# A change to a kernel

A Trainium2 kernel in raw Bass. Each change is traced through the code before it is run; then its result is given, and at the end why.

## The inputs

The reference program's inputs, by name, type and shape:

~~~text
x: float32 [64, 64, 512]
itok_B_0_6: int32 [64]
itok_B_1_198: int32 [64]
cond_1: float32 [64, 1]
itok_B_0_7: int32 [64]
L0_cond_W: float32 [512, 512]
L0_cond_A: float32 [8, 16, 512]
L0_cond_Bm: float32 [8, 512, 16]
L0_cond_scalings: float32 [8]
L1_cond_weights: float32 [200, 64, 64]
L2_cond_Wq: float32 [512, 512]
L2_cond_Wk: float32 [512, 512]
L2_cond_Wv: float32 [512, 512]
L2_cond_Wo: float32 [512, 512]
L3_cond_weights: float32 [8, 64, 64]
~~~

## The kernel

This version passes the check below. Parts that the changes do not touch are left out, as marked.

~~~python
import math
from contextlib import ExitStack
import concourse.bass as bass
from concourse import mybir
F32 = mybir.dt.float32
F32R = mybir.dt.float32r
I32 = mybir.dt.int32
ALU = mybir.AluOpType
ACT = mybir.ActivationFunctionType
AX = mybir.AxisListType
P = 128
SEQS, S, D = 64, 64, 512
NC = D // P
TILES = 2
PT = TILES * P
PAIRS = SEQS * S // PT
PSEQ = PT // S
SEQT = P // S
HEADS, HD = 16, 32
JG = P // HD
HG = 2
ADAPTERS, RANK = 8, 16
MASKED = -1.0e30
BETA_MAX = 4.0
BANK = 512
NW = 5
W0, WQ, WK, WV, WO = range(NW)
OUT, MIX, SC = (0, 1), (2, 3), (4, 5, 6, 7)
X1T, Q = SC[0:2], SC[2:4]
SQ = 32
BLOCKS = PT // SQ
DOWN = OUT[1]
def cond_resid_kernel(nc, x, idx0, idx1, cond, idx3, W, A, Bm, scal, w1, Wq, Wk, Wv, Wo, w3, out):
    x_v = x.rearrange("(i t b) s d -> i (b s) t d", t=TILES, b=SEQT)
    x_blocks = x.rearrange("(i q) (h j) (g n) -> i g j (q h) n", q=PSEQ, j=SQ, g=JG)
    out_v = out.rearrange("(i t b) s d -> i (b s) t d", t=TILES, b=SEQT)
    b_parts = nc.dram_tensor("b_parts", [2, ADAPTERS * RANK, D], F32, kind="Internal").ap()
    with ExitStack() as ctx:
        def sb(name, shape, dt=F32):
            return ctx.enter_context(nc.sbuf_tensor(name, shape, dt))
        def sem(name):
            return ctx.enter_context(nc.semaphore(name))
        ctx.enter_context(nc.allow_non_contiguous_dma(reason="a few small tables are loaded once"))
        ident = sb("ident", [P, P])
        own = sb("own", [P, S])
        zero = sb("zero", [P, TILES])
        mask = sb("mask", [P, S])
        block_mask = sb("block_mask", [P, P])
        idx0_row = sb("idx0_row", [1, SEQS], I32)
        scal_rows = sb("scal_rows", [P, 1])
        own_rows = sb("own_rows", [PSEQ * RANK, PSEQ])
        idx1_row = sb("idx1_row", [1, SEQS], I32)
        idx3_row = sb("idx3_row", [1, SEQS], I32)
        cond_all = sb("cond_all", [P, SEQS])
        beta = sb("beta", [P, SEQS])
        w_hi = sb("w_hi", [P, NW, NC, D], F32R)
        w_lo = sb("w_lo", [P, NW, NC, D], F32R)
        a_all = sb("a_all", [P, NC, 2, P], F32R)
        b_hi = sb("b_hi", [P, D], F32R)
        b_lo = sb("b_lo", [P, D], F32R)
        x_in = sb("x_in", [P, BLOCKS, P])
        xT = sb("xT", [P, NC, PT])
        xT_hi = sb("xT_hi", [P, NC, PT], F32R)
        xT_lo = sb("xT_lo", [P, NC, PT], F32R)
        a_sel = sb("a_sel", [P, NC, 2, PSEQ * RANK], F32R)
        b_sel = sb("b_sel", [3 * SEQT * RANK, TILES, D], F32R)
        xa_low = sb("xa_low", [PSEQ * RANK, PT])
        xa_sum = sb("xa_sum", [PSEQ * RANK, PT])
        xa = sb("xa", [PSEQ * RANK, PT])
        xa_hi = sb("xa_hi", [PSEQ * RANK, PT], F32R)
        xa_parts = sb("xa_parts", [3 * SEQT * RANK, TILES, P], F32R)
        x0 = sb("x0", [P, TILES, D])
        x1_both = sb("x1_both", [P, 2, TILES, D])
        x1 = x1_both[:, 0]
        x1_kept = x1_both[:, 1]
        x1T_hi = sb("x1T_hi", [P, NC, PT], F32R)
        x1T_lo = sb("x1T_lo", [P, NC, PT], F32R)
        qkT = sb("qkT", [P, 2, NC, PT])
        qT = qkT[:, 0]
        kT = qkT[:, 1]
        v = sb("v", [P, TILES, D])
        probs = sb("probs", [P, HG, HEADS * S])
        row_max = sb("row_max", [P, HG, HEADS])
        row_sum = sb("row_sum", [P, HG, HEADS])
        row_inv = sb("row_inv", [P, HG, HEADS])
        probsT = sb("probsT", [P, HG, HEADS * S])
        attnT_hi = sb("attnT_hi", [P, NC, PT], F32R)
        attnT_lo = sb("attnT_lo", [P, NC, PT], F32R)
        x2_y = sb("x2_y", [P, 2, TILES, D])
        x2 = x2_y[:, 0]
        y = x2_y[:, 1]
        x_first = x2_y[:, 1]
        w1_in = sb("w1_in", [P, TILES, S])
        w3_in = sb("w3_in", [P, TILES, S])
        w1_own = sb("w1_own", [P, TILES, S])
        w3_own = sb("w3_own", [P, TILES, S])
        a_nat = v[:, 0, :]
        b_nat = v[:, 1, :].rearrange("p (c n) -> p c n", c=NC)
        b_in = x0[:, 0, :]
        def as_stage(ap, pattern):
            return ap.rearrange(pattern, d=D)
        stage = {W0: as_stage(probsT[:], "p t (c d) -> p (t c) d"),
# ... lines 103 to 107 left out
        banks = ctx.enter_context(nc.psum_tensor("banks", [P, 8 * BANK], F32))
        bank = [banks[:, b * BANK:(b + 1) * BANK] for b in range(8)]
# ... lines 110 to 133 left out
        x1_mm = sem("x1_mm")
        x1T_mm = sem("x1T_mm")
        k_mm = sem("k_mm")
        q_mm = sem("q_mm")
# ... lines 138 to 146 left out
        xT_split = sem("xT_split")
        a_ready = sem("a_ready")
        xa_low_done = sem("xa_low_done")
        xa_summed = sem("xa_summed")
        xa_scaled = sem("xa_scaled")
        xa_hi_done = sem("xa_hi_done")
        xa_hi_placed = sem("xa_hi_placed")
        xa_lo_placed = sem("xa_lo_placed")
        x0_copied_act = sem("x0_copied_act")
        x0_copied_dve = sem("x0_copied_dve")
        x1_copied_act = sem("x1_copied_act")
        x1_copied_dve = sem("x1_copied_dve")
        x1_kept_done = sem("x1_kept_done")
        x1_hi_done = sem("x1_hi_done")
        x1_split = sem("x1_split")
        k_copied_act = sem("k_copied_act")
        k_copied_dve = sem("k_copied_dve")
        q_scaled = sem("q_scaled")
        v_copied = sem("v_copied")
        s_masked = sem("s_masked")
        s_max = sem("s_max")
        s_less_max = sem("s_less_max")
        exp_done = sem("exp_done")
        sum_done = sem("sum_done")
        inv_done = sem("inv_done")
# ... lines 172 to 176 left out
        attn_split = sem("attn_split")
        x2_added = sem("x2_added")
        y_copied_act = sem("y_copied_act")
        y_copied_dve = sem("y_copied_dve")
        w1_ready = sem("w1_ready")
        w3_ready = sem("w3_ready")
        GROUP_B, GROUP_A = 0, 1
        GROUPS_OF = {W0: range(2, 6), WK: range(6, 10), WQ: range(10, 14), WV: range(14, 18), WO: range(18, 22)}
        ring = [6, 7, 0, 6, 7, 4, 5, 0, 6, 7, 0, 6, 7, 0, 1, 0, 1, 0, 0, 0, 0, 0]
        GROUPS = len(ring)
        def bank_of_group(g):
            return bank[ring[g]]
        def heads(ap):
            return ap.rearrange("p (h k) -> p h k", k=S)
        def tok(t):
            return slice(t * P, (t + 1) * P)
        def half(b):
            return slice(b * 64, (b + 1) * 64)
        def key_columns(m, t, r):
            at = (m // 2 * TILES + t) * P + r * S
            return slice(at, at + S)
        def own_tokens(t, r):
            return slice(t * P + r * S, t * P + (r + 1) * S)
        def attn_of(ap, r):
            return ap.rearrange("p m (t b s) -> p b m t s", t=TILES, b=SEQT)[:, r]
        def attn_bank(r):
            return bank[OUT[r]].rearrange("p (m t s) -> p m t s", m=NC, t=TILES)
        def every_fourth(ap, c):
            return ap.rearrange("q (p c) -> q c p", c=NC)[:, c, :]
        def in_rows_of_b(ap):
            return ap.rearrange("q (p c) -> q c p", c=NC)
        def in_chunks(ap):
            return ap.rearrange("p (c n) -> p c n", n=P)
        def after(i, n):
            return not isinstance(i, int) or 0 <= i + n < PAIRS
        def out_banks(i):
            return OUT if after(i, 1) else MIX
        def last_attn(ap, t, r):
            return ap.rearrange("p m (t b s) -> p m t b s", t=TILES, b=SEQT)[:, :, t, r]
        def last_attn_bank(t, r):
            return bank[SC[TILES * t + r]][:, 0:PT].rearrange("p (m s) -> p m s", m=NC)
        HALF_D = D // 2
        block = ctx.enter_context(nc.Block())
        LAST_ALIKE = PAIRS - 4
        def in_steps(engine, step):
            step(0)
            with engine.Fori(1, LAST_ALIKE + 1) as i:
                step(i)
            for i in range(LAST_ALIKE + 1, PAIRS):
                step(i)
        @block.sync
        def _(sp):
            sp.sem_inc(y_stored, 1)
            def pair_indices(row, rows, i):
                return [sp.value_load(row[0:1, bass.ds(i * PSEQ + n, 1)], min_val=0, max_val=rows - 1)
                        for n in range(PSEQ)]
            def gather(dst, table, at, arrived, moved):
                for n in range(PSEQ):
                    t, b = divmod(n, SEQT)
                    sp.dma_start(dst[half(b ^ t if moved else b), t, :],
                                 table[bass.ds(at[n], 1), :, :].rearrange("a c e -> (a c) e")).then_inc(arrived, 16)
            def gather_b(at):
                for n in range(PSEQ):
                    t, b = divmod(n, SEQT)
                    for k, part in enumerate((0, 0, 1)):
                        row = (k * SEQT + b) * RANK
                        sp.dma_start(b_sel[row:row + RANK, t, :].bitcast(F32),
                                     b_parts[part, bass.ds(at[n] * RANK, RANK), :]).then_inc(b_loaded, 16)
            def load_x(i):
                for g in range(JG):
                    sp.dma_start(x_in[g * SQ:(g + 1) * SQ], x_blocks[i, g] if isinstance(i, int)
                                 else x_blocks[bass.ds(i, 1), g].rearrange("a j b n -> (a j) b n"))\
                        .then_inc(x_loaded, 16)
            def store_y(i):
                sp.wait_ge(y_copied_act, i + 1)
                sp.wait_ge(y_copied_dve, i + 1)
                sp.dma_start(out_v[i] if isinstance(i, int)
                             else out_v[bass.ds(i, 1)].rearrange("a p t d -> (a p) t d"), y).then_inc(y_stored, 16)
            sp.dma_start(idx0_row[:], idx0.rearrange("(a n) -> a n", a=1)).then_inc(idx0_loaded, 16)
            sp.dma_start(scal_rows[:], scal.unsqueeze(1).to_broadcast([ADAPTERS, RANK])).then_inc(scal_loaded, 16)
            sp.dma_start(a_nat, A.rearrange("n r d -> (n r) d")).then_inc(a_loaded, 16)
            sp.dma_start(idx1_row[:], idx1.rearrange("(a n) -> a n", a=1)).then_inc(w1_loaded, 16)
# ... lines 259 to 273 left out
            def gather_w1(i):
                at = pair_indices(idx1_row, w1.shape[0], i)
                sp.wait_ge(w1_ready, i)
                gather(w1_in, w1, at, w1_loaded, False)
            def turned_in(i):
                sp.wait_ge(x_turned, i - 1)
                load_x(i)
            def gather_own_b(i):
                at = pair_indices(idx0_row, ADAPTERS, i)
                sp.wait_ge(x0_mm, TILES * i)
                gather_b(at)
# ... lines 285 to 288 left out
            def step(i):
                if after(i, 2):
                    gather_own_b(i + 2)
                if after(i, -1):
                    store_y(i - 1)
                if after(i, 3):
                    turned_in(i + 3)
                if after(i, 1):
                    at3 = pair_indices(idx3_row, w3.shape[0], i + 1)
                    sp.wait_ge(w3_ready, i + 1)
                    gather(w3_in, w3, at3, w3_loaded, True)
                if after(i, 3):
                    gather_w1(i + 3)
# ... lines 302 to 309 left out
        def _(pe):
            def turn(g, pieces, ordered=None):
                earlier = [n for n in range(g) if ring[n] == ring[g]]
                if earlier:
                    pe.wait_ge(turned_lo, earlier[-1] + 1)
                to = in_chunks(bank_of_group(g)) if ordered is None else ordered(bank_of_group(g))
                turn_pieces(g, to, pieces, range(NC))
            def turn_pieces(g, to, pieces, which):
                for c in which:
                    last = nc.tensor.transpose(to[:, c, :], pieces[c], ident[:])
                if which[-1] == NC - 1:
                    last.then_inc(turned, 1)
            def pieces_of(k, dc):
                if k == W0:
                    return [every_fourth(stage[k][:, oc, :], dc) for oc in range(NC)]
                return [stage[k][:, oc, dc * P:(dc + 1) * P] for oc in range(NC)]
            def turn_part(k, dc):
                if dc == 0:
                    if k == W0:
                        pe.wait_ge(diag_added, 1)
                    else:
                        pe.wait_ge(w_loaded[k], 16)
                turn(GROUPS_OF[k][dc], pieces_of(k, dc))
            def turn_first_x():
                pe.wait_ge(x_first_loaded, 16)
                for t in range(TILES):
                    for c in range(NC):
                        last = nc.tensor.transpose(bank[SC[t]][:, c * P:(c + 1) * P],
                                                   every_fourth(x_first[:, t, :], c), ident[:])
                    last.then_inc(xT_mm, 1)
            def adapters_down(i):
                pe.wait_ge(a_ready, i + 1)
                pe.wait_ge(xT_split, i + 1)
                for c in range(NC):
                    for part in (xT_hi, xT_lo):
                        last = nc.tensor.matmul(bank[DOWN][:, 0:PT], a_sel[:, c, :, :].rearrange("p a n -> p (a n)"),
                                                part[:, c, :], start=(c == 0 and part is xT_hi),
                                                stop=(c == NC - 1 and part is xT_lo))
                last.then_inc(xa_mm, 1)
            def layer0_part(t, c):
                nc.tensor.matmul(bank[MIX[t]][:], xT_hi[:, c, tok(t)], w_hi[:, W0, c, :],
                                 start=(c == 0), stop=False)
                nc.tensor.matmul(bank[MIX[t]][:], xT_hi[:, c, tok(t)], w_lo[:, W0, c, :],
                                 start=False, stop=False)
                nc.tensor.matmul(bank[MIX[t]][:], xT_lo[:, c, tok(t)], w_hi[:, W0, c, :],
                                 start=False, stop=False)
            def layer0_dense():
                for t in range(TILES):
                    for c in range(NC):
                        layer0_part(t, c)
            def adapters_up(i):
                pe.wait_ge(b_loaded, 16 * 3 * PSEQ * (i + 1))
                pe.wait_ge(xa_hi_placed, i + 1)
                pe.wait_ge(xa_lo_placed, i + 1)
                for t in range(TILES):
                    nc.tensor.matmul(bank[MIX[t]][:], xa_parts[:, t, :], b_sel[:, t, :],
                                     start=False, stop=True).then_inc(x0_mm, 1)
            def mix(rows_of, w_own, out_banks, done):
                for t in range(TILES):
                    for r in range(SEQT):
                        nc.tensor.matmul(bank[out_banks[t]][half(r ^ t), :], w_own[half(r), t, :],
                                         rows_of[half(r), t, :], start=True, stop=True).then_inc(done, 1)
            def layer1_ready(i):
                pe.wait_ge(w1_ready, i + 1)
                pe.wait_ge(x0_copied_act, i + 1)
                pe.wait_ge(x0_copied_dve, i + 1)
            def layer1():
                mix(x0, w1_own, MIX, x1_mm)
            def turn_x1(i, t, pieces):
                for c in pieces:
                    last = nc.tensor.transpose(bank[X1T[t]][:, c * P:(c + 1) * P],
                                               x1[:, t, c * P:(c + 1) * P], ident[:])
                if pieces[-1] == NC - 1:
                    last.then_inc(x1T_mm, 1)
            def project_T(w, out_banks, m, split=None):
                out_ap = bank[out_banks[m // 2]][:, (m % 2) * PT:(m % 2 + 1) * PT]
                cols = slice(m * P, (m + 1) * P)
                for c in range(NC):
                    nc.tensor.matmul(out_ap, w_hi[:, w, c, cols], x1T_hi[:, c, :], start=(c == 0), stop=False)
                    nc.tensor.matmul(out_ap, w_lo[:, w, c, cols], x1T_hi[:, c, :], start=False, stop=False)
                if split is not None:
                    pe.wait_ge(x1_split, split)
                for c in range(NC):
                    last = nc.tensor.matmul(out_ap, w_hi[:, w, c, cols], x1T_lo[:, c, :], start=False,
                                            stop=(c == NC - 1))
                return last
            def key_part(i, m):
                last = project_T(WK, MIX, m, split=TILES * (i + 1) if m == 0 else None)
                if m % 2 == 1:
                    last.then_inc(k_mm, 1)
            def query_part(m):
                last = project_T(WQ, Q, m)
                if m % 2 == 1:
                    last.then_inc(q_mm, 1)
# ... lines 404 to 417 left out
            def scores(i):
# ... lines 419 to 430 left out
                last.then_inc(s_mm, 1)
            def turn_probs(i, g, pieces):
                for at in pieces:
                    n, c = divmod(at, NC)
                    last = nc.tensor.transpose(bank[SC[2 * g + n]][:, c * P:(c + 1) * P],
                                               probs[:, g, at * P:(at + 1) * P], ident[:])
                if pieces[-1] == 2 * NC - 1:
                    last.then_inc(pT_mm, 1)
            def pT_copied(i, groups):
                pe.wait_ge(pT_copied_act, HG * i + groups)
                pe.wait_ge(pT_copied_dve, HG * i + groups)
            def attend():
                for t in range(TILES):
                    for m in range(NC):
                        for r in range(SEQT):
                            for j in range(JG):
                                at = j % 2 * BANK + (m // 2 * TILES + t) * P + m % 2 * S
                                head = (JG * m + j) * HD
                                last = nc.tensor.matmul(
                                    attn_bank(r)[j * HD:(j + 1) * HD, m, t, :], v[half(r), t, head:head + HD],
                                    probsT[half(r), j // 2, at:at + S], start=True, stop=True)
                last.then_inc(av_mm, 1)
            def attend_last():
                for t in range(TILES):
                    for m in range(NC):
                        for r in range(SEQT):
                            for j in range(JG):
                                at = j % 2 * BANK + (m // 2 * TILES + t) * P + m % 2 * S
                                head = (JG * m + j) * HD
                                last = nc.tensor.matmul(
                                    last_attn_bank(t, r)[j * HD:(j + 1) * HD, m, :], v[half(r), t, head:head + HD],
                                    probsT[half(r), j // 2, at:at + S], start=True, stop=True)
                    last.then_inc(av_mm, 1)
# ... lines 464 to 481 left out
            def layer3_ready(i):
                pe.wait_ge(w3_ready, i + 1)
                pe.wait_ge(x2_added, TILES * (i + 1))
            def layer3(i):
                mix(x2, w3_own, out_banks(i), y_mm)
            def step(i):
                prev, nxt, nxt2 = after(i, -1), after(i, 1), after(i, 2)
                values(i)
                if prev:
                    for t in range(TILES):
                        layer2_out(i - 1, t)
                if nxt:
                    layer0_dense()
                    adapters_up(i + 1)
                if prev and nxt:
                    layer3_ready(i - 1)
                pe.wait_ge(probs_done[0], i + 1)
                turn_probs(i, 0, range(8))
                if prev and nxt:
                    layer3(i - 1)
                if nxt:
                    layer1_ready(i + 1)
                pe.wait_ge(probs_done[1], i + 1)
                turn_probs(i, 1, range(1))
                if nxt:
                    layer1()
                else:
                    layer3_ready(i - 1)
                turn_probs(i, 1, range(1, 8))
                if not nxt:
                    layer3(i - 1)
                    pT_copied(i, HG)
                    attend_last()
                    return
                pT_copied(i, 1)
                pe.wait_ge(x1_copied_act, i + 2)
                turn_x1(i + 1, 0, range(NC))
                pe.wait_ge(x1_copied_dve, i + 2)
                turn_x1(i + 1, 1, range(NC - 1))
                if prev:
                    pe.wait_ge(y_copied_act, i)
                    pe.wait_ge(y_copied_dve, i)
                else:
                    pe.wait_ge(v_copied, TILES)
                pT_copied(i, HG)
                turn_x1(i + 1, 1, range(NC - 1, NC))
                attend()
                pe.wait_ge(x1_hi_done, TILES * (i + 2))
                for m in range(NC):
                    key_part(i + 1, m)
                    if not prev and m > 1:
                        if m == 2:
                            pe.wait_ge(attn_split, SEQT)
                        turn_part(WO, m - 2)
                for m in range(NC):
                    query_part(m)
                    if not prev and m < 2:
                        turn_part(WO, m + 2)
                if nxt2:
                    pe.wait_ge(attn_split, SEQT * (i + 1))
                    adapters_down(i + 2)
                scores(i + 1)
# ... lines 544 to 558 left out
                    adapters_down(0)
                else:
                    turn_part(WK, c - 1)
            adapters_up(0)
            turn_part(WK, 3)
            pe.wait_ge(w_loaded[WQ], 16)
            pe.wait_ge(turned_lo, GROUPS_OF[WK][1] + 1)
            first_q = GROUPS_OF[WQ][0]
            turn_pieces(first_q, in_chunks(bank_of_group(first_q)), pieces_of(WQ, 0), range(NC - 1))
            layer1_ready(0)
            turn_pieces(first_q, in_chunks(bank_of_group(first_q)), pieces_of(WQ, 0), range(NC - 1, NC))
            layer1()
            for c in (1, 2):
                turn_part(WQ, c)
            pe.wait_ge(x1_copied_act, 1)
            turn_x1(0, 0, range(NC))
            pe.wait_ge(x1_copied_dve, 1)
            turn_x1(0, 1, range(NC))
            turn_part(WQ, 3)
            turn_part(WV, 0)
            pe.wait_ge(turned_lo, GROUPS_OF[WK][-1] + 1)
            pe.wait_ge(x1_hi_done, TILES)
            for m in range(NC):
                key_part(0, m)
                if m > 0:
                    turn_part(WV, m)
            pe.wait_ge(turned_lo, GROUPS_OF[WQ][-1] + 1)
            for m in range(NC):
                query_part(m)
            pe.wait_ge(turned_lo, GROUPS_OF[WV][-1] + 1)
            adapters_down(1)
            scores(0)
            in_steps(pe, step)
            for t in range(TILES):
                layer2_out(PAIRS - 1, t)
            pe.wait_ge(w3_ready, PAIRS)
            pe.wait_ge(x2_added, TILES * (PAIRS - 1) + 1)
            for r in range(SEQT):
                nc.tensor.matmul(bank[MIX[0]][half(r), :], w3_own[half(r), 0, :], x2[half(r), 0, :],
                                 start=True, stop=True).then_inc(y_mm, 1)
            pe.wait_ge(x2_added, TILES * PAIRS)
            pe.wait_ge(y_copied_act, PAIRS - 1)
            for n, to in enumerate((MIX[1], OUT[0])):
                for r in range(SEQT):
                    nc.tensor.matmul(bank[to][half(1 - r), 0:HALF_D], w3_own[half(r), 1, :],
                                     x2[half(r), 1, n * HALF_D:(n + 1) * HALF_D], start=True, stop=True)\
                        .then_inc(y_mm, 1)
        @block.scalar
        def _(act):
            def copy(dst, src):
                return nc.scalar.activation(dst, src, ACT.Copy)
            def load_w(k, matrix):
                act.dma_start(stage[k], matrix.rearrange("(c p) d -> p c d", p=P)).then_inc(w_loaded[k], 16)
# ... lines 612 to 615 left out
            def take_hi(g, dst, src=None):
                act.wait_ge(turned, g + 1)
                copy(dst, bank_of_group(g) if src is None else src).then_inc(turned_hi, 1)
            def x_hi(i):
                act.wait_ge(x_turned, i)
                if not (isinstance(i, int) and i == 1):
                    act.wait_ge(x0_mm, TILES * i)
                copy(xT_hi[:], xT[:]).then_inc(xT_hi_done, 1)
            def select_a(i):
                if not (isinstance(i, int) and i == 0):
                    act.wait_ge(xa_mm, i)
                for n in range(PSEQ):
                    at = act.value_load(idx0_row[0:1, bass.ds(i * PSEQ + n, 1)], min_val=0, max_val=ADAPTERS - 1)
                    last = copy(a_sel[:, :, :, n * RANK:(n + 1) * RANK], a_all[:, :, :, bass.ds(at * RANK, RANK)])
                last.then_inc(a_ready, 1)
            def xa_low_part(i):
                act.wait_ge(xa_mm, i + 1)
                copy(xa_low[:], bank[DOWN][half(1), 0:PT]).then_inc(xa_low_done, 1)
            def xa_hi_part(i):
                act.wait_ge(xa_scaled, i + 1)
                copy(xa_hi[:], xa[:]).then_inc(xa_hi_done, 1)
                act.wait_ge(xa_hi_done, i + 1)
                if not (isinstance(i, int) and i == 0):
                    act.wait_ge(x0_mm, TILES * i)
                n = SEQT * RANK
                for t in range(TILES):
                    for part in (0, 2):
                        last = copy(xa_parts[part * n:(part + 1) * n, t, :], xa_hi[t * n:(t + 1) * n, tok(t)])
                last.then_inc(xa_hi_placed, 1)
            def x0_copy(i):
                act.wait_ge(x0_mm, TILES * i + 1)
                copy(x0[:, 0, :], bank[MIX[0]]).then_inc(x0_copied_act, 1)
            def x1_copy(i):
                if not (isinstance(i, int) and i == 0):
                    act.wait_ge(x1_kept_done, i)
                act.wait_ge(x1_mm, TILES * SEQT * i + SEQT)
                copy(x1[:, 0, :], bank[MIX[0]]).then_inc(x1_copied_act, 1)
            def x1T_hi_part(i):
                for t in range(TILES):
                    act.wait_ge(x1T_mm, TILES * i + t + 1)
                    copy(x1T_hi[:, :, tok(t)], in_chunks(bank[X1T[t]])).then_inc(x1_hi_done, 1)
            def copy_k(i):
                act.wait_ge(k_mm, 2 * i + 1)
                copy(kT[:, 0:2, :], bank[MIX[0]].rearrange("p (m n) -> p m n", n=PT)).then_inc(k_copied_act, 1)
            def copy_v(i, t):
                act.wait_ge(v_mm, TILES * i + t + 1)
                copy(v[:, t, :], bank[OUT[t]]).then_inc(v_copied, 1)
            def exp(i, g):
                act.wait_ge(s_less_max, HG * i + g + 1)
                nc.scalar.activation(probs[:, g, :], probs[:, g, :], ACT.Exp).then_inc(exp_done, 1)
            def copy_pT(i, g):
                act.wait_ge(pT_mm, HG * i + g + 1)
                copy(probsT[:, g, 0:BANK], bank[SC[2 * g]]).then_inc(pT_copied_act, 1)
            def copy_y(i):
                act.wait_ge(y_stored, 1 + 16 * i)
                act.wait_ge(y_mm, TILES * SEQT * i + SEQT)
                copy(y[:, 0, :], bank[out_banks(i)[0]]).then_inc(y_copied_act, 1)
            def step(i):
                prev, nxt, nxt2 = after(i, -1), after(i, 1), after(i, 2)
                if nxt2:
                    select_a(i + 2)
                for g in range(HG):
                    copy_v(i, g)
                    exp(i, g)
                if nxt:
                    x0_copy(i + 1)
                copy_pT(i, 0)
                if prev:
                    copy_y(i - 1)
                if nxt:
                    x1_copy(i + 1)
                copy_pT(i, 1)
                if nxt:
                    x1T_hi_part(i + 1)
                if not nxt:
                    for t in range(TILES):
                        act.wait_ge(av_mm, i + t + 1)
                        copy(last_attn(attnT_hi[:], t, 0), last_attn_bank(t, 0)).then_inc(attn_hi_done_act, 1)
                    return
                act.wait_ge(av_mm, i + 1)
                copy(attn_of(attnT_hi[:], 0), attn_bank(0)).then_inc(attn_hi_done_act, 1)
                if nxt2:
                    x_hi(i + 2)
                if nxt:
                    if not prev:
                        take_hi(GROUPS_OF[WO][0], w_hi[:, WO, 0, :])
                    copy_k(i + 1)
                    if not prev:
                        for c in range(1, NC):
                            take_hi(GROUPS_OF[WO][c], w_hi[:, WO, c, :])
                    if nxt2:
                        xa_low_part(i + 2)
                        xa_hi_part(i + 2)
            def take_matrix(k):
                for c, g in enumerate(GROUPS_OF[k]):
                    take_hi(g, w_hi[:, k, c, :])
            for t in range(TILES):
                act.wait_ge(xT_mm, t + 1)
                copy(xT_hi[:, :, tok(t)], in_chunks(bank[SC[t]])).then_inc(first_hi_done, 1)
            load_w(WK, Wk)
            act.wait_ge(turned, GROUP_B + 1)
# ... lines 717 to 747 left out
            act.wait_ge(y_mm, TILES * SEQT * (PAIRS - 1) + SEQT)
            copy(y[:, 0, :], bank[MIX[0]]).then_inc(y_copied_act, 1)
            act.wait_ge(y_mm, TILES * SEQT * (PAIRS - 1) + 3 * SEQT)
            copy(y[:, 1, HALF_D:D], bank[OUT[0]][:, 0:HALF_D]).then_inc(y_copied_act, 1)
        @block.vector
        def _(dve):
            def copy(dst, src):
                return nc.vector.tensor_copy(dst, src)
            def rest(dst, whole, hi):
                return nc.vector.tensor_tensor(dst, whole, hi.bitcast(F32), ALU.subtract)
            def take_lo(g, dst, hi, src=None):
                dve.wait_ge(turned_hi, g + 1)
                rest(dst, bank_of_group(g) if src is None else src, hi).then_inc(turned_lo, 1)
            def turn_x(i):
                dve.wait_ge(x_loaded, 16 * JG * i)
                nc.vector.transpose(xT[:].rearrange("p c (b j) -> p b c j", j=SQ),
                                    x_in[:].rearrange("p b (e c) -> p b c e", c=NC)).then_inc(x_turned, 1)
            def x_lo(i):
                dve.wait_ge(xT_hi_done, i)
                rest(xT_lo[:], xT[:], xT_hi[:]).then_inc(xT_split, 1)
            def sum_xa(i):
                dve.wait_ge(xa_low_done, i + 1)
                nc.vector.tensor_tensor(xa_sum[:], bank[DOWN][half(0), 0:PT], xa_low[:], ALU.add)\
                    .then_inc(xa_summed, 1)
            def scale_xa(i):
                dve.wait_ge(xa_summed, i + 1)
                nc.vector.tensor_tensor(
                    xa[:].rearrange("p (b s) -> p b s", s=S), xa_sum[:].rearrange("p (b s) -> p b s", s=S),
                    own_rows[:].unsqueeze(2).to_broadcast([PSEQ * RANK, PSEQ, S]), ALU.mult).then_inc(xa_scaled, 1)
            def xa_lo_part(i):
                dve.wait_ge(xa_hi_done, i + 1)
                if not (isinstance(i, int) and i == 0):
                    dve.wait_ge(x0_mm, TILES * i)
                n = SEQT * RANK
                for t in range(TILES):
                    rows = slice(t * n, (t + 1) * n)
                    last = rest(xa_parts[n:2 * n, t, :], xa[rows, tok(t)], xa_hi[rows, tok(t)])
                last.then_inc(xa_lo_placed, 1)
            def x0_copy(i):
                dve.wait_ge(x0_mm, TILES * (i + 1))
                copy(x0[:, 1, :], bank[MIX[1]]).then_inc(x0_copied_dve, 1)
            def x1_copy(i):
                if not (isinstance(i, int) and i == 0):
                    dve.wait_ge(x1_kept_done, i)
                dve.wait_ge(x1_mm, TILES * SEQT * (i + 1))
                copy(x1[:, 1, :], bank[MIX[1]]).then_inc(x1_copied_dve, 1)
            def x1T_lo_part(i):
                for t in range(TILES):
                    dve.wait_ge(x1_hi_done, TILES * i + t + 1)
                    rest(x1T_lo[:, :, tok(t)], in_chunks(bank[X1T[t]]), x1T_hi[:, :, tok(t)]).then_inc(x1_split, 1)
            def copy_k(i):
                dve.wait_ge(k_mm, 2 * (i + 1))
                copy(kT[:, 2:4, :], bank[MIX[1]].rearrange("p (m n) -> p m n", n=PT)).then_inc(k_copied_dve, 1)
            def scale_q(i):
                for n in range(2):
                    dve.wait_ge(q_mm, 2 * i + n + 1)
                    nc.vector.tensor_tensor(
                        qT[:, 2 * n:2 * n + 2, :].rearrange("p m (q s) -> p m q s", s=S),
                        bank[Q[n]].rearrange("p (m q s) -> p m q s", m=2, s=S),
                        beta[:, bass.ds(i * PSEQ, PSEQ)].unsqueeze(1).unsqueeze(3)
                        .to_broadcast([P, 2, PSEQ, S]), ALU.mult).then_inc(q_scaled, 1)
            def mask_and_max(i, g):
                dve.wait_ge(s_mm, i + 1)
                for n in range(2):
                    last = nc.vector.tensor_tensor(
                        heads(probs[:, g, n * BANK:(n + 1) * BANK]), heads(bank[SC[2 * g + n]]),
                        mask[:].unsqueeze(1).to_broadcast([P, HEADS // 2, S]), ALU.add)
                last.then_inc(s_masked, 1)
                dve.wait_ge(s_masked, HG * i + g + 1)
                nc.vector.tensor_reduce(row_max[:, g, :], heads(probs[:, g, :]), AX.X, ALU.max).then_inc(s_max, 1)
            def sums(i, g):
                dve.wait_ge(exp_done, HG * i + g + 1)
                nc.vector.tensor_reduce(row_sum[:, g, :], heads(probs[:, g, :]), AX.X, ALU.add).then_inc(sum_done, 1)
                dve.wait_ge(sum_done, HG * i + g + 1)
                nc.vector.reciprocal(row_inv[:, g, :], row_sum[:, g, :]).then_inc(inv_done, 1)
                if g == 1:
                    dve.wait_ge(inv_done, HG * i + g + 1)
                    nc.vector.tensor_tensor(heads(probs[:, g, :]), heads(probs[:, g, :]),
                                            row_inv[:, g, :].unsqueeze(2).to_broadcast([P, HEADS, S]),
                                            ALU.mult).then_inc(probs_done[g], 1)
            def copy_y(i):
                dve.wait_ge(y_stored, 1 + 16 * i)
                dve.wait_ge(y_mm, TILES * SEQT * (i + 1))
                copy(y[:, 1, :], bank[out_banks(i)[1]]).then_inc(y_copied_dve, 1)
            def add_x1(i, t):
                dve.wait_ge(x1_kept_done, i + 1)
                dve.wait_ge(x2_mm, TILES * i + t + 1)
                nc.vector.tensor_tensor(x2[:, t, :], bank[out_banks(i)[t]], x1_kept[:, t, :], ALU.add).then_inc(x2_added, 1)
            def copy_pT(i, g):
                dve.wait_ge(pT_mm, HG * i + g + 1)
                copy(probsT[:, g, BANK:2 * BANK], bank[SC[2 * g + 1]]).then_inc(pT_copied_dve, 1)
            def step(i):
                prev, nxt, nxt2 = after(i, -1), after(i, 1), after(i, 2)
                for g in range(HG):
                    mask_and_max(i, g)
                for g in range(HG):
                    sums(i, g)
                if prev:
                    for t in range(TILES):
                        add_x1(i - 1, t)
                if nxt:
                    x0_copy(i + 1)
                copy_pT(i, 0)
                if prev:
                    copy_y(i - 1)
                if nxt:
                    x1_copy(i + 1)
                copy_pT(i, 1)
                if nxt:
                    x1T_lo_part(i + 1)
                if not nxt:
                    for t in range(TILES):
                        dve.wait_ge(av_mm, i + t + 1)
                        copy(last_attn(attnT_hi[:], t, 1), last_attn_bank(t, 1)).then_inc(attn_hi_done_dve, 1)
                        for r, done in enumerate((attn_hi_done_act, attn_hi_done_dve)):
                            dve.wait_ge(done, i + t + 1)
                            rest(last_attn(attnT_lo[:], t, r), last_attn_bank(t, r),
                                 last_attn(attnT_hi[:], t, r)).then_inc(attn_split, 1)
                    return
                dve.wait_ge(av_mm, i + 1)
                copy(attn_of(attnT_hi[:], 1), attn_bank(1)).then_inc(attn_hi_done_dve, 1)
                for r, done in enumerate((attn_hi_done_act, attn_hi_done_dve)):
                    dve.wait_ge(done, i + 1)
                    rest(attn_of(attnT_lo[:], r), attn_bank(r), attn_of(attnT_hi[:], r)).then_inc(attn_split, 1)
                if nxt2:
                    turn_x(i + 2)
                    x_lo(i + 2)
                if nxt:
                    if not prev:
                        for c in range(2):
                            take_lo(GROUPS_OF[WO][c], w_lo[:, WO, c, :], w_hi[:, WO, c, :])
                    copy_k(i + 1)
                    if not prev:
                        for c in range(2, NC):
                            take_lo(GROUPS_OF[WO][c], w_lo[:, WO, c, :], w_hi[:, WO, c, :])
                    scale_q(i + 1)
                    if nxt2:
                        sum_xa(i + 2)
                        scale_xa(i + 2)
                        xa_lo_part(i + 2)
            def take_matrix(k):
                for c, g in enumerate(GROUPS_OF[k]):
                    take_lo(g, w_lo[:, k, c, :], w_hi[:, k, c, :])
# ... lines 891 to 918 left out
            take_matrix(WV)
            def by_tile(ap, t, r):
                return ap[:].rearrange("p (i t r) -> p i t r", t=TILES, r=SEQT)[:, :, t, r]
            dve.wait_ge(cond_loaded, 16)
            for t in range(TILES):
                for r in range(SEQT):
                    nc.vector.tensor_scalar(by_tile(beta, t, r), by_tile(cond_all, t, r ^ t), BETA_MAX,
                                            1.0 / math.sqrt(HD), ALU.min, ALU.mult).then_inc(tables_done, 1)
            dve.wait_ge(tables_done, PSEQ)
# ... lines 928 to 935 left out
            for t in range(TILES):
                add_x1(PAIRS - 1, t)
            dve.wait_ge(y_mm, TILES * SEQT * (PAIRS - 1) + 2 * SEQT)
            dve.wait_ge(y_stored, 1 + 16 * (PAIRS - 1))
            copy(y[:, 1, 0:HALF_D], bank[MIX[1]][:, 0:HALF_D]).then_inc(y_copied_dve, 1)
        @block.gpsimd
        def _(pool):
            def add_identity(dst, src):
                return nc.gpsimd.tensor_tensor(dst[:], src[:], own[:].unsqueeze(1).to_broadcast([P, TILES, S]),
                                               ALU.add)
            def build_w1(i):
                if not (isinstance(i, int) and i == 0):
                    pool.wait_ge(x1_mm, TILES * SEQT * i)
                pool.wait_ge(w1_loaded, 16 * (1 + PSEQ) + 16 * PSEQ * i)
                add_identity(w1_own, w1_in).then_inc(w1_ready, 1)
            def build_w3(i):
                if not (isinstance(i, int) and i == 0):
                    pool.wait_ge(y_mm, TILES * SEQT * i)
                pool.wait_ge(w3_loaded, 16 * (1 + PSEQ) + 16 * PSEQ * i)
                add_identity(w3_own, w3_in).then_inc(w3_ready, 1)
            def with_rows(op, g, rows, done):
                nc.gpsimd.tensor_tensor(heads(probs[:, g, :]), heads(probs[:, g, :]),
                                        rows[:, g, :].unsqueeze(2).to_broadcast([P, HEADS, S]), op).then_inc(done, 1)
            def keep_x1(i):
                if after(i, -1):
                    pool.wait_ge(x2_added, TILES * i)
                pool.wait_ge(x1_copied_act, i + 1)
                pool.wait_ge(x1_copied_dve, i + 1)
                nc.gpsimd.tensor_tensor(x1_kept, x1, zero[:].unsqueeze(2).to_broadcast([P, TILES, D]), ALU.add)\
                    .then_inc(x1_kept_done, 1)
            def step(i):
                for g in range(HG):
                    pool.wait_ge(s_max, HG * i + g + 1)
                    with_rows(ALU.subtract, g, row_max, s_less_max)
                pool.wait_ge(inv_done, HG * i + 1)
                with_rows(ALU.mult, 0, row_inv, probs_done[0])
                keep_x1(i)
                build_w3(i)
                if after(i, 2):
                    build_w1(i + 2)
            nc.gpsimd.memset(ident[:], 0.0).then_inc(ident_step, 1)
            nc.gpsimd.memset(zero[:], 0.0)
            nc.gpsimd.memset(block_mask[:], 0.0).then_inc(consts_step, 1)
            nc.gpsimd.memset(own_rows[:], 1.0).then_inc(consts_step, 1)
            pool.wait_ge(ident_step, 1)
            nc.gpsimd.affine_select(out=ident[:], in_=ident[:], compare_op=ALU.not_equal, fill=1.0, base=0,
                                    pattern=[[-1, P]], channel_multiplier=1).then_inc(ident_step, 1)
            pool.wait_ge(consts_step, 2)
            nc.gpsimd.affine_select(out=block_mask[:], in_=block_mask[:], compare_op=ALU.is_ge, fill=MASKED, base=0,
                                    pattern=[[-1, P]], channel_multiplier=1).then_inc(consts_step, 1)
            nc.gpsimd.affine_select(out=own_rows[:], in_=own_rows[:], compare_op=ALU.is_ge, fill=0.0, base=0,
                                    pattern=[[-RANK, PSEQ]], channel_multiplier=1).then_inc(consts_step, 1)
            pool.wait_ge(consts_step, 4)
            nc.gpsimd.affine_select(out=own_rows[:], in_=own_rows[:], compare_op=ALU.is_ge, fill=0.0, base=RANK - 1,
                                    pattern=[[RANK, PSEQ]], channel_multiplier=-1).then_inc(consts_step, 1)
            pool.wait_ge(ident_step, 2)
            pool.wait_ge(consts_step, 5)
            for b in range(SEQT):
                nc.gpsimd.tensor_copy(mask[half(b), :], block_mask[half(b), half(b)]).then_inc(consts_step, 1)
                pool.wait_ge(consts_step, 6 + 2 * b)
                nc.gpsimd.tensor_copy(own[half(b), :], ident[half(b), half(b)]).then_inc(consts_step, 1)
                pool.wait_ge(consts_step, 7 + 2 * b)
            pool.wait_ge(b_in_loaded, 16)
            nc.gpsimd.tensor_copy(b_nat.rearrange("p c (n r) -> p n c r", r=RANK),
                                  b_in.rearrange("p (n c r) -> p n c r", n=ADAPTERS, c=NC)).then_inc(b_ordered, 1)
            build_w1(0)
            build_w1(1)
            in_steps(pool, step)
_INS = ['x', 'itok_B_0_6', 'itok_B_1_198', 'cond_1', 'itok_B_0_7', 'L0_cond_W', 'L0_cond_A', 'L0_cond_Bm',
        'L0_cond_scalings', 'L1_cond_weights', 'L2_cond_Wq', 'L2_cond_Wk', 'L2_cond_Wv', 'L2_cond_Wo',
        'L3_cond_weights']
_OUTS = [((64, 64, 512), 'float32')]
def kernel(**inputs):
# ... lines 1009 to 1014 left out
    for name in _INS:
        a = _np.ascontiguousarray(inputs[name])
        arrays[f"in_{name}_dram"] = a
        args.append(nc.dram_tensor(f"in_{name}_dram", a.shape, _mybir.dt.from_np(a.dtype), kind="ExternalInput").ap())
    for i, (shape, dtype) in enumerate(_OUTS):
        dt = _mybir.dt.from_np(_np.dtype(dtype))
        args.append(nc.dram_tensor(f"out_{i}_dram", shape, dt, kind="ExternalOutput").ap())
# ... lines 1022 to 1026 left out
~~~

## The check

Each version is built for the chip and then run in the instruction-level simulator with its race detector on. The run must end, and the outputs must be finite and agree with the reference within bounds. A version can fail by a data race, a semaphore race, a deadlock, NaN or inf, wrong values, a read of memory that it has not written, or a refusal by the build. The simulator fills memory that was never written with NaN and refuses most reads of bytes that still belong to an earlier tile.

## Change 1, to the kernel above

~~~diff
--- before.py
+++ after.py
@@ -43,7 +43,6 @@
         ctx.enter_context(nc.allow_non_contiguous_dma(reason="a few small tables are loaded once"))
         ident = sb("ident", [P, P])
         own = sb("own", [P, S])
-        zero = sb("zero", [P, TILES])
         mask = sb("mask", [P, S])
         block_mask = sb("block_mask", [P, P])
         idx0_row = sb("idx0_row", [1, SEQS], I32)
@@ -70,9 +69,7 @@
         xa_hi = sb("xa_hi", [PSEQ * RANK, PT], F32R)
         xa_parts = sb("xa_parts", [3 * SEQT * RANK, TILES, P], F32R)
         x0 = sb("x0", [P, TILES, D])
-        x1_both = sb("x1_both", [P, 2, TILES, D])
-        x1 = x1_both[:, 0]
-        x1_kept = x1_both[:, 1]
+        x1 = sb("x1", [P, TILES, D])
         x1T_hi = sb("x1T_hi", [P, NC, PT], F32R)
         x1T_lo = sb("x1T_lo", [P, NC, PT], F32R)
         qkT = sb("qkT", [P, 2, NC, PT])
@@ -156,7 +153,6 @@
         x0_copied_dve = sem("x0_copied_dve")
         x1_copied_act = sem("x1_copied_act")
         x1_copied_dve = sem("x1_copied_dve")
-        x1_kept_done = sem("x1_kept_done")
         x1_hi_done = sem("x1_hi_done")
         x1_split = sem("x1_split")
         k_copied_act = sem("k_copied_act")
@@ -201,6 +197,10 @@
             return ap.rearrange("p m (t b s) -> p b m t s", t=TILES, b=SEQT)[:, r]
         def attn_bank(r):
             return bank[OUT[r]].rearrange("p (m t s) -> p m t s", m=NC, t=TILES)
+        def x1T_of(ap, q):
+            return attn_of(ap, q)
+        def x1T_bank(q):
+            return bank[X1T[q]].rearrange("p (c t s) -> p c t s", c=NC, t=TILES)
         def every_fourth(ap, c):
             return ap.rearrange("q (p c) -> q c p", c=NC)[:, c, :]
         def in_rows_of_b(ap):
@@ -375,10 +375,12 @@
                 pe.wait_ge(x0_copied_dve, i + 1)
             def layer1():
                 mix(x0, w1_own, MIX, x1_mm)
-            def turn_x1(i, t, pieces):
+            def layer1_T(pieces):
                 for c in pieces:
-                    last = nc.tensor.transpose(bank[X1T[t]][:, c * P:(c + 1) * P],
-                                               x1[:, t, c * P:(c + 1) * P], ident[:])
+                    for t in range(TILES):
+                        for r in range(SEQT):
+                            last = nc.tensor.matmul(x1T_bank(r ^ t)[:, c, t, :], x0[half(r), t, c * P:(c + 1) * P],
+                                                    w1_own[half(r), t, :], start=True, stop=True)
                 if pieces[-1] == NC - 1:
                     last.then_inc(x1T_mm, 1)
             def project_T(w, out_banks, m, split=None):
@@ -514,18 +516,17 @@
                     attend_last()
                     return
                 pT_copied(i, 1)
-                pe.wait_ge(x1_copied_act, i + 2)
-                turn_x1(i + 1, 0, range(NC))
-                pe.wait_ge(x1_copied_dve, i + 2)
-                turn_x1(i + 1, 1, range(NC - 1))
+                layer1_T(range(NC - 1))
                 if prev:
                     pe.wait_ge(y_copied_act, i)
                     pe.wait_ge(y_copied_dve, i)
                 else:
                     pe.wait_ge(v_copied, TILES)
                 pT_copied(i, HG)
-                turn_x1(i + 1, 1, range(NC - 1, NC))
+                layer1_T(range(NC - 1, NC))
                 attend()
+                pe.wait_ge(x1_copied_act, i + 2)
+                pe.wait_ge(x1_copied_dve, i + 2)
                 pe.wait_ge(x1_hi_done, TILES * (i + 2))
                 for m in range(NC):
                     key_part(i + 1, m)
@@ -568,15 +569,14 @@
             layer1_ready(0)
             turn_pieces(first_q, in_chunks(bank_of_group(first_q)), pieces_of(WQ, 0), range(NC - 1, NC))
             layer1()
+            layer1_T(range(NC))
             for c in (1, 2):
                 turn_part(WQ, c)
-            pe.wait_ge(x1_copied_act, 1)
-            turn_x1(0, 0, range(NC))
-            pe.wait_ge(x1_copied_dve, 1)
-            turn_x1(0, 1, range(NC))
             turn_part(WQ, 3)
             turn_part(WV, 0)
             pe.wait_ge(turned_lo, GROUPS_OF[WK][-1] + 1)
+            pe.wait_ge(x1_copied_act, 1)
+            pe.wait_ge(x1_copied_dve, 1)
             pe.wait_ge(x1_hi_done, TILES)
             for m in range(NC):
                 key_part(0, m)
@@ -646,14 +646,14 @@
                 act.wait_ge(x0_mm, TILES * i + 1)
                 copy(x0[:, 0, :], bank[MIX[0]]).then_inc(x0_copied_act, 1)
             def x1_copy(i):
-                if not (isinstance(i, int) and i == 0):
-                    act.wait_ge(x1_kept_done, i)
+                if not (isinstance(i, int) and i < 2):
+                    act.wait_ge(x2_added, TILES * (i - 1))
                 act.wait_ge(x1_mm, TILES * SEQT * i + SEQT)
                 copy(x1[:, 0, :], bank[MIX[0]]).then_inc(x1_copied_act, 1)
             def x1T_hi_part(i):
-                for t in range(TILES):
-                    act.wait_ge(x1T_mm, TILES * i + t + 1)
-                    copy(x1T_hi[:, :, tok(t)], in_chunks(bank[X1T[t]])).then_inc(x1_hi_done, 1)
+                act.wait_ge(x1T_mm, i + 1)
+                for q in range(SEQT):
+                    copy(x1T_of(x1T_hi[:], q), x1T_bank(q)).then_inc(x1_hi_done, 1)
             def copy_k(i):
                 act.wait_ge(k_mm, 2 * i + 1)
                 copy(kT[:, 0:2, :], bank[MIX[0]].rearrange("p (m n) -> p m n", n=PT)).then_inc(k_copied_act, 1)
@@ -787,14 +787,14 @@
                 dve.wait_ge(x0_mm, TILES * (i + 1))
                 copy(x0[:, 1, :], bank[MIX[1]]).then_inc(x0_copied_dve, 1)
             def x1_copy(i):
-                if not (isinstance(i, int) and i == 0):
-                    dve.wait_ge(x1_kept_done, i)
+                if not (isinstance(i, int) and i < 2):
+                    dve.wait_ge(x2_added, TILES * (i - 1))
                 dve.wait_ge(x1_mm, TILES * SEQT * (i + 1))
                 copy(x1[:, 1, :], bank[MIX[1]]).then_inc(x1_copied_dve, 1)
             def x1T_lo_part(i):
-                for t in range(TILES):
-                    dve.wait_ge(x1_hi_done, TILES * i + t + 1)
-                    rest(x1T_lo[:, :, tok(t)], in_chunks(bank[X1T[t]]), x1T_hi[:, :, tok(t)]).then_inc(x1_split, 1)
+                for q in range(SEQT):
+                    dve.wait_ge(x1_hi_done, SEQT * i + q + 1)
+                    rest(x1T_of(x1T_lo[:], q), x1T_bank(q), x1T_of(x1T_hi[:], q)).then_inc(x1_split, 1)
             def copy_k(i):
                 dve.wait_ge(k_mm, 2 * (i + 1))
                 copy(kT[:, 2:4, :], bank[MIX[1]].rearrange("p (m n) -> p m n", n=PT)).then_inc(k_copied_dve, 1)
@@ -830,9 +830,9 @@
                 dve.wait_ge(y_mm, TILES * SEQT * (i + 1))
                 copy(y[:, 1, :], bank[out_banks(i)[1]]).then_inc(y_copied_dve, 1)
             def add_x1(i, t):
-                dve.wait_ge(x1_kept_done, i + 1)
+                dve.wait_ge(x1_copied_act, i + 1)
                 dve.wait_ge(x2_mm, TILES * i + t + 1)
-                nc.vector.tensor_tensor(x2[:, t, :], bank[out_banks(i)[t]], x1_kept[:, t, :], ALU.add).then_inc(x2_added, 1)
+                nc.vector.tensor_tensor(x2[:, t, :], bank[out_banks(i)[t]], x1[:, t, :], ALU.add).then_inc(x2_added, 1)
             def copy_pT(i, g):
                 dve.wait_ge(pT_mm, HG * i + g + 1)
                 copy(probsT[:, g, BANK:2 * BANK], bank[SC[2 * g + 1]]).then_inc(pT_copied_dve, 1)
@@ -945,7 +945,7 @@
                                                ALU.add)
             def build_w1(i):
                 if not (isinstance(i, int) and i == 0):
-                    pool.wait_ge(x1_mm, TILES * SEQT * i)
+                    pool.wait_ge(x1T_mm, i)
                 pool.wait_ge(w1_loaded, 16 * (1 + PSEQ) + 16 * PSEQ * i)
                 add_identity(w1_own, w1_in).then_inc(w1_ready, 1)
             def build_w3(i):
@@ -956,25 +956,16 @@
             def with_rows(op, g, rows, done):
                 nc.gpsimd.tensor_tensor(heads(probs[:, g, :]), heads(probs[:, g, :]),
                                         rows[:, g, :].unsqueeze(2).to_broadcast([P, HEADS, S]), op).then_inc(done, 1)
-            def keep_x1(i):
-                if after(i, -1):
-                    pool.wait_ge(x2_added, TILES * i)
-                pool.wait_ge(x1_copied_act, i + 1)
-                pool.wait_ge(x1_copied_dve, i + 1)
-                nc.gpsimd.tensor_tensor(x1_kept, x1, zero[:].unsqueeze(2).to_broadcast([P, TILES, D]), ALU.add)\
-                    .then_inc(x1_kept_done, 1)
             def step(i):
                 for g in range(HG):
                     pool.wait_ge(s_max, HG * i + g + 1)
                     with_rows(ALU.subtract, g, row_max, s_less_max)
                 pool.wait_ge(inv_done, HG * i + 1)
                 with_rows(ALU.mult, 0, row_inv, probs_done[0])
-                keep_x1(i)
                 build_w3(i)
                 if after(i, 2):
                     build_w1(i + 2)
             nc.gpsimd.memset(ident[:], 0.0).then_inc(ident_step, 1)
-            nc.gpsimd.memset(zero[:], 0.0)
             nc.gpsimd.memset(block_mask[:], 0.0).then_inc(consts_step, 1)
             nc.gpsimd.memset(own_rows[:], 1.0).then_inc(consts_step, 1)
             pool.wait_ge(ident_step, 1)
~~~

### Trace

1. Hunks in order.
- `zero` is dropped. `x1_both` [P,2,TILES,D] becomes a single `x1` [P,TILES,D], and `x1_kept` and the semaphore `x1_kept_done` go.
- `x1T_of` and `x1T_bank` are added over `X1T = SC[0:2]`, banks 4 and 5.
- `turn_x1` becomes `layer1_T`: matmuls of `x0` and `w1_own` into banks 4 and 5, with one `x1T_mm` per pair.
- In PE `step` and in the prologue, the `x1_copied_*` waits move down to before `key_part`.
- ACT and DVE `x1_copy` now wait on `x2_added`. The hi and lo parts go by q.
- `add_x1` reads `x1` and waits on `x1_copied_act`.
- `build_w1` waits on `x1T_mm`. `keep_x1` and the memset of `zero` go.

2. Is `layer1_T` the right mathematics? A matmul gives lhsT.T @ rhs. The stationary operand `x0[half(r), t, c*P:(c+1)*P]` is [64,128] and the moving operand `w1_own[half(r), t, :]` is [64,64], so the output is [128,64] = x1 transposed for sequence (t,r). In `mix` the same sequence lands on rows `half(r ^ t)` of tile t, which is token t*128+(r^t)*64. `x1T_of(ap, q)` with q = r^t selects b = q, the same tokens. `x1T_bank(q)[:, c, t, :]` holds 4*2*64 = 512 floats, one bank. Shapes and placement agree, and fp32 operands go into fp32 PSUM.

3. Counts of `x1T_mm`. `pieces[-1] == NC - 1` holds once per pair, in `range(NC)` or `range(NC - 1, NC)`. ACT waits for i+1, and `build_w1(i)` for i. For i=1 the prologue's `layer1_T(range(NC))` supplies 1. For i=2, step 0's last piece supplies 2. `x1_hi_done` gets two per pair, and PE asks for `TILES * (i + 2)`, so the counts meet.

4. Are `w1_own` and `x0` still whole while read? `build_w1(i)` waits for the last transposed matmul of pair i-1, and PE matmuls complete in program order. `x0_copy(i+1)` waits on `x0_mm` from `adapters_up(i+1)`, issued after `layer1_T` for pair i. Both reads are covered.

5. Are banks 4 and 5 free? In the prologue, `ring[5]=4` and `ring[6]=5`; PE has waited for `turned_lo >= GROUPS_OF[WK][1] + 1 = 8`, so groups 0 to 7 are drained. In step i, `pT_copied(i, 1)` covers SC[0] by ACT and SC[1] by DVE. The next overwriting, `scores(i+1)`, follows `key_part`'s wait for `x1_split` = 2(i+2), after the last read of both banks.

6. Do row tiles share a bank? For one c the order is (t0,r0) to bank 4, (t0,r1) to bank 5, (t1,r0) to bank 5, (t1,r1) to bank 4. So bank 5 gets adjacent writes from rows 64-127 and then rows 0-63, over all four quadrants. The Trainium skill's PSUM page says that different row tiles may not access one bank at the same time and that software must keep them apart. It reports a collision, or wrong sums for very narrow writes. The printed `attend` keeps row half r in `attn_bank(r)`, and `mix` sends the two halves of a tile to different quadrants. No wait separates the new pair. On the chip this is a hazard; whether the race detector models overlap between two matmuls of the same queue is not shown. It remains a possible fault.

7. MIX banks. `layer1` fills banks 2 and 3. `key_part(i+1)` overwrites them after `x1_copied_act >= i+2` and `x1_copied_dve >= i+2`, now directly before it. `attend` in between writes banks 0 and 1, already guarded by `y_copied_*` or `v_copied`. Moving those waits loses nothing.

8. Who still needs `x1` when `x1_copy` writes it? The old code kept pair i in `x1_kept` during step i, and `x1_copy(i+1)` waited for that copy. Now there is one buffer. Trips:
- Prologue: `layer1()` yields pair 0, whose copies bring `x1_copied_act` to 1. `x1` = pair 0.
- Step 0: `prev` is false, so no `add_x1`. `x1_copy(1)` skips the new wait (`i < 2`), waits for `x1_mm`, and writes pair 1 over pair 0.
- Step 1: DVE reaches `add_x1(0, t)`, which reads `x1[:, t, :]`. Its contents are pair 1.

Could `add_x1(0)` run before the overwrite? It waits for `x2_mm` of pair 0. The printed call `layer2_out(i - 1, t)` is in PE step 1, and PE step 0 has already passed `pe.wait_ge(x1_copied_act, i + 2)` and the DVE one with value 2. DVE's own order also puts `x1_copy(1)` of step 0 ahead of `add_x1(0)` in step 1. So pair 1 is always there first. The body of `layer2_out` is left out, but the add itself is printed.

9. A middle trip, step 10: `add_x1(9)` comes before `x1_copy(11)` in DVE order. Step 9 ran `x1_copy(10)`, whose wait is `x2_added >= TILES * 9 = 18`, meaning pairs 0 to 8 added. Pair 9's add, which needs the old contents, is not required. `add_x1(9)` therefore adds pair 10's residual. With PAIRS = 16, step 15 runs `add_x1(14)` on pair 15's rows; only the closing `add_x1(15)` finds its own pair.

10. Is that also a race? The write of pair 1 precedes the read through `x1_copied_*` (2), PE and `x2_mm`. The next write, `x1_copy(2)`, waits for `x2_added >= 2`, both adds of pair 0. The accesses are ordered, just in the wrong sequence. The data are written and finite, so neither NaN nor an unwritten read follows. `add_x1` waits only for `x1_copied_act` at i+1, but PE's waits cover the DVE half; for the final pair, step 14's PE waits reach 16.

11. Does anything wait on removed increments? No printed line still waits on `x1_kept_done` or reads `zero`. The `stage` entries at lines 103 to 107 are left out, so a mention of `x1_both` there cannot be settled. The new `x2_added` waits lag by a pair, so no cycle forms: `x1_copy(i)` in step i-1 needs adds of pair i-2, which precede it in that step.

12. Weighing. The residual mix-up is certain on every schedule: pairs 0 to 14 add the next pair's x1, an error of the size of the activations, after a run that should end. The row-tile sharing of banks 4 and 5 would come earlier if the detector counts it, but that is only possible. The forecast is finite wrong values, with a PSUM conflict as the alternative.

Verdict before the run: it gives wrong values (chance of passing: 4 in 100).

### Result

The version failed with a data race.

~~~text
PsumBankConflict: PSUM bank conflict (core 0): PE WRITE(banks) and the earlier PE WRITE(banks) both use PSUM bank 5, partitions 0-31, and nothing orders them: the earlier instruction is PE instruction #92 and engine PE is only synchronized with PE instructions through #78. PSUM collision: two Tensor Engine matmuls from different row tiles (stationary operands at SBUF partitions 64 and 0, tiling mode 64x128) write the same PSUM bank quadrant (partitions 0-127 and 0-127) without ordering. The PE array runs different row tiles of one tiling mode concurrently; on trn2 this is NRT error 1004 (PSUM_COLLISION) at 4 or more fp32 columns per matmul and silently wrong sums at 1-2 columns.
Prior Instruction I-1343 :  PE Matmult out=[dt.float32@banks_set+2560:[[4096, 128], [1, 64]]] in=[dt.float32@w1_own_set+8192:[[128, 64], [1, 64]], dt.float32@x0_set+65536:[[1024, 64], [1, 128]]] start_tensor_calc=True stop_tensor_calc=True tile_size=(64, 128) tile_position=(64, 0) 
Current Instruction I-1344 :  PE Matmult out=[dt.float32@banks_set+2624:[[4096, 128], [1, 64]]] in=[dt.float32@w1_own_set+64:[[128, 64], [1, 64]], dt.float32@x0_set+512:[[1024, 64], [1, 128]]] start_tensor_calc=True stop_tensor_calc=True tile_size=(64, 128) tile_position=(0, 0) 
~~~

## Trying a fix

Step 6 found it: I-1343 at column 2560 is (t0, r1), I-1344 at 2624 is (t1, r0), both in bank 5. Indexing by `r` gives each bank one row tile. Steps 8 and 9 found the still hidden residual fault, whose two live pairs need two buffers.

~~~diff
--- before.py
+++ after.py
@@ -71,4 +71,5 @@
         x0 = sb("x0", [P, TILES, D])
         x1 = sb("x1", [P, TILES, D])
+        x1_kept = sb("x1_kept", [P, TILES, D])
         x1T_hi = sb("x1T_hi", [P, NC, PT], F32R)
         x1T_lo = sb("x1T_lo", [P, NC, PT], F32R)
@@ -154,4 +155,5 @@
         x1_copied_act = sem("x1_copied_act")
         x1_copied_dve = sem("x1_copied_dve")
+        x1_kept_done = sem("x1_kept_done")
         x1_hi_done = sem("x1_hi_done")
         x1_split = sem("x1_split")
@@ -198,8 +200,6 @@
         def attn_bank(r):
             return bank[OUT[r]].rearrange("p (m t s) -> p m t s", m=NC, t=TILES)
-        def x1T_of(ap, q):
-            return attn_of(ap, q)
-        def x1T_bank(q):
-            return bank[X1T[q]].rearrange("p (c t s) -> p c t s", c=NC, t=TILES)
+        def x1T_bank(r):
+            return bank[X1T[r]].rearrange("p (c t s) -> p c t s", c=NC, t=TILES)
         def every_fourth(ap, c):
             return ap.rearrange("q (p c) -> q c p", c=NC)[:, c, :]
@@ -380,5 +380,5 @@
                     for t in range(TILES):
                         for r in range(SEQT):
-                            last = nc.tensor.matmul(x1T_bank(r ^ t)[:, c, t, :], x0[half(r), t, c * P:(c + 1) * P],
+                            last = nc.tensor.matmul(x1T_bank(r)[:, c, t, :], x0[half(r), t, c * P:(c + 1) * P],
                                                     w1_own[half(r), t, :], start=True, stop=True)
                 if pieces[-1] == NC - 1:
@@ -647,12 +647,14 @@
                 copy(x0[:, 0, :], bank[MIX[0]]).then_inc(x0_copied_act, 1)
             def x1_copy(i):
-                if not (isinstance(i, int) and i < 2):
-                    act.wait_ge(x2_added, TILES * (i - 1))
+                if not (isinstance(i, int) and i == 0):
+                    act.wait_ge(x1_kept_done, i)
                 act.wait_ge(x1_mm, TILES * SEQT * i + SEQT)
                 copy(x1[:, 0, :], bank[MIX[0]]).then_inc(x1_copied_act, 1)
             def x1T_hi_part(i):
                 act.wait_ge(x1T_mm, i + 1)
-                for q in range(SEQT):
-                    copy(x1T_of(x1T_hi[:], q), x1T_bank(q)).then_inc(x1_hi_done, 1)
+                for r in range(SEQT):
+                    for t in range(TILES):
+                        last = copy(x1T_hi[:, :, own_tokens(t, r ^ t)], x1T_bank(r)[:, :, t, :])
+                    last.then_inc(x1_hi_done, 1)
             def copy_k(i):
                 act.wait_ge(k_mm, 2 * i + 1)
@@ -788,12 +790,15 @@
                 copy(x0[:, 1, :], bank[MIX[1]]).then_inc(x0_copied_dve, 1)
             def x1_copy(i):
-                if not (isinstance(i, int) and i < 2):
-                    dve.wait_ge(x2_added, TILES * (i - 1))
+                if not (isinstance(i, int) and i == 0):
+                    dve.wait_ge(x1_kept_done, i)
                 dve.wait_ge(x1_mm, TILES * SEQT * (i + 1))
                 copy(x1[:, 1, :], bank[MIX[1]]).then_inc(x1_copied_dve, 1)
             def x1T_lo_part(i):
-                for q in range(SEQT):
-                    dve.wait_ge(x1_hi_done, SEQT * i + q + 1)
-                    rest(x1T_of(x1T_lo[:], q), x1T_bank(q), x1T_of(x1T_hi[:], q)).then_inc(x1_split, 1)
+                for r in range(SEQT):
+                    dve.wait_ge(x1_hi_done, SEQT * i + r + 1)
+                    for t in range(TILES):
+                        cols = own_tokens(t, r ^ t)
+                        last = rest(x1T_lo[:, :, cols], x1T_bank(r)[:, :, t, :], x1T_hi[:, :, cols])
+                    last.then_inc(x1_split, 1)
             def copy_k(i):
                 dve.wait_ge(k_mm, 2 * (i + 1))
@@ -831,7 +836,7 @@
                 copy(y[:, 1, :], bank[out_banks(i)[1]]).then_inc(y_copied_dve, 1)
             def add_x1(i, t):
-                dve.wait_ge(x1_copied_act, i + 1)
+                dve.wait_ge(x1_kept_done, i + 1)
                 dve.wait_ge(x2_mm, TILES * i + t + 1)
-                nc.vector.tensor_tensor(x2[:, t, :], bank[out_banks(i)[t]], x1[:, t, :], ALU.add).then_inc(x2_added, 1)
+                nc.vector.tensor_tensor(x2[:, t, :], bank[out_banks(i)[t]], x1_kept[:, t, :], ALU.add).then_inc(x2_added, 1)
             def copy_pT(i, g):
                 dve.wait_ge(pT_mm, HG * i + g + 1)
@@ -954,4 +959,10 @@
                 pool.wait_ge(w3_loaded, 16 * (1 + PSEQ) + 16 * PSEQ * i)
                 add_identity(w3_own, w3_in).then_inc(w3_ready, 1)
+            def keep_x1(i):
+                if after(i, -1):
+                    pool.wait_ge(x2_added, TILES * i)
+                pool.wait_ge(x1_copied_act, i + 1)
+                pool.wait_ge(x1_copied_dve, i + 1)
+                nc.gpsimd.tensor_copy(x1_kept[:], x1[:]).then_inc(x1_kept_done, 1)
             def with_rows(op, g, rows, done):
                 nc.gpsimd.tensor_tensor(heads(probs[:, g, :]), heads(probs[:, g, :]),
@@ -963,4 +974,5 @@
                 pool.wait_ge(inv_done, HG * i + 1)
                 with_rows(ALU.mult, 0, row_inv, probs_done[0])
+                keep_x1(i)
                 build_w3(i)
                 if after(i, 2):
~~~

Bank 4 now takes only rows 0 to 63 and bank 5 only rows 64 to 127; `own_tokens(t, r ^ t)` sends the pieces to their tokens. Each bank still adds one to `x1_hi_done` and `x1_split`. The kept pair closes the residual fault and returns 4 KiB per partition, which fitted before. `zero` stays out. Left-out prologue lines and the order of added copies are the remaining risk, judged small. Chance of passing: 88 in 100.

The patched version passed the check.

The run confirms that the whole patch passes; it was not run on a chip. It cures the bank fault and keeps `layer1_T`. It gives up the single residual buffer: the Pool copy returns, and with it the `x1_kept_done` waits. No run tested the residual hunks alone. The forecast's "Bank 4 now takes only rows 0 to 63" holds for `layer1_T`; `turn_probs` writes banks 4 and 5 from all 128 partitions.

## Why change 1 failed

The rule is on the Trainium skill's PSUM page: different row tiles may not write one bank quadrant at the same time, and software must keep them apart. Disjoint columns do not help. The old `turn_x1` transposed full 128-partition tiles, so no two row tiles met. The fault is real on a chip: with 64 columns per matmul, the page and the message both give error 1004.

The residual's rule: two pairs live at once need two buffers.

The trace in hindsight. Step 6 found the right pair, bank and rule, then left it as "a possible fault" because "whether the race detector models overlap between two matmuls of the same queue is not shown". Step 12 ranked it below wrong values on that ground. The check counts a data race as a failure, and the page cited in step 6 puts the ordering on software. `layer1_T(range(NC))` also runs in the prologue, before any output can be compared.

Steps 8 and 9 hold when recounted: `x1_copy(1)` in step 0 precedes `add_x1(0)` in step 1, so the single `x1` would give pairs 0 to 14 the next pair's residual. No run showed that result, since the check stopped first and the patched version mends both faults at once: `add_x1` reads `x1_kept`, and `x1_copy` waits for `x1_kept_done`.

To carry over. When full-height PE operations are replaced by matmuls on part of the rows, list row tile, bank and quadrants for every pair that nothing orders, neighbours or not: two row tiles of one tiling mode writing one bank quadrant without such ordering is a fault even on one queue and at disjoint columns.
